# A change to a kernel

A Trainium2 kernel in Tile. Each change is traced through the code before it is run; then its result is given, and at the end why.

## The inputs

The reference program's inputs, by name, type and shape:

~~~text
x: float32 [8, 128, 64, 64]
L0_conv_off_w: float32 [27, 128, 3, 3]
L0_conv_off_b: float32 [27]
L0_conv_w: float32 [128, 128, 3, 3]
L0_conv_b: float32 [128]
L0_conv_gamma: float32 [128]
L0_conv_beta: float32 [128]
L1_conv_gate_w: float32 [4, 128]
L1_conv_gate_b: float32 [4]
L1_conv_gate_bias: float32 [4]
L1_conv_expert_w: float32 [4, 128, 128, 3, 3]
L1_conv_expert_b: float32 [4, 128]
L1_conv_shared_w: float32 [128, 128, 3, 3]
L1_conv_shared_b: float32 [128]
~~~

## The kernel

This version passes the check below. Parts that the changes do not touch are left out, as marked.

~~~python
from contextlib import ExitStack
import concourse.bass as bass
import concourse.tile as tile
from concourse import mybir
from concourse._compat import with_exitstack
from concourse.masks import make_identity
F32 = mybir.dt.float32
I32 = mybir.dt.int32
AF = mybir.ActivationFunctionType
ALU = mybir.AluOpType
AX = mybir.AxisListType
PSUM = bass.MemoryType.PSUM
DRAM = bass.MemoryType.DRAM
P = 128
H = W = 64
HW = H * W
HP = WP = H + 2
TAPS = 9
NT = HW // P
CH = 512
NCH = HW // CH
TPC = CH // P
TH = NT // 2
NQ = HP * WP // P
TQ = 4
MARGIN = WP + 1
NE = 4
TOPK = 2
GN_EPS = 1e-5
BN_EPS = 1e-5
REACH = 2
NR = 2 * REACH + 1
T = 4
Q = T + 2 * REACH
HALF = Q * Q
NCOL = 15
NROW = H // T
NB = NROW // 2
GT = 3
NGR = NCOL // GT
M = 3 * T
WB = W + 2
ROWPAD = REACH
NQI = H + 2 * ROWPAD
XSTEP = TAPS * T
YSTEP = TAPS * W
GROW = NR * YSTEP
BLOCK = "block"
OFF_AT = 16
XROW = (NCOL + 1) * T * XSTEP
PLANE = 3 * WB
ROW = 3 * PLANE
# ... lines 53 to 71 left out
):
    nc = tc.nc
    B = x.shape[0]
    const = ctx.enter_context(tc.tile_pool(name="const", bufs=1))
    small = ctx.enter_context(tc.tile_pool(name="small", bufs=2))
    dram = ctx.enter_context(tc.tile_pool(name="dram", bufs=1, space=DRAM))
    gsel = const.tile([P, 32, 4], F32, name="gsel")
# ... lines 79 to 88 left out
    nhalf = const.tile([P, 1], F32, name="nhalf")
    nc.gpsimd.memset(nhalf, -0.5)
    db_sb = const.tile([P, 1], F32, name="db_sb")
    gamma_sb = const.tile([P, 1], F32, name="gamma_sb")
    beta_sb = const.tile([P, 1], F32, name="beta_sb")
    ydram = [dram.tile([P, HW], F32, name=f"yd{b}") for b in range(B)]
    ymv = const.tile([P, 2], F32, name="ymv")
    def rsqrt(dst, var, eps):
        ve = small.tile([P, 1], F32, name="ve")
        nc.vector.tensor_scalar(ve, var, eps, None, ALU.add)
        nc.gpsimd.tensor_tensor(dst, ve, nhalf, ALU.pow)
    def group_affine(ps_s, stats, scale=None, shift=None):
        mv = small.tile([P, 2], F32, name="mv")
        nc.vector.bn_aggr(mv, stats)
        pm = ps_s.tile([P, 4], F32, name="pm", tag="pss")
        nc.tensor.matmul(pm[:, 0:1], lhsT=gsel, rhs=mv[:, 0:1], start=True, stop=True)
        d = small.tile([P, 1], F32, name="d")
        nc.vector.tensor_tensor(d, mv[:, 0:1], pm[:, 0:1], ALU.subtract)
        e = small.tile([P, 1], F32, name="e")
        nc.vector.scalar_tensor_tensor(e, d, d, mv[:, 1:2], ALU.mult, ALU.add)
        pv = ps_s.tile([P, 4], F32, name="pv", tag="pss")
        nc.tensor.matmul(pv[:, 0:1], lhsT=gsel, rhs=e, start=True, stop=True)
        gm = small.tile([P, 1], F32, name="gm")
        nc.vector.tensor_tensor(gm, mv[:, 0:1], d, ALU.subtract)
        if scale is None:
            scale = small.tile([P, 1], F32, name="scale")
            shift = small.tile([P, 1], F32, name="shift")
        rsqrt(scale, pv[:, 0:1], GN_EPS)
        nc.vector.scalar_tensor_tensor(shift, gm, -1.0, scale, ALU.mult, ALU.mult)
        pooled = small.tile([P, 1], F32, name="pooled")
        nc.vector.tensor_tensor(pooled, d, scale, ALU.mult)
        return scale, shift, pooled
    def clear_border(t):
        nc.gpsimd.memset(t[:, 0, :], 0.0)
        nc.gpsimd.memset(t[:, HP - 1, :], 0.0)
        nc.gpsimd.memset(t[:, 1 : HP - 1, 0:1], 0.0)
        nc.gpsimd.memset(t[:, 1 : HP - 1, WP - 1 : WP], 0.0)
    def padded(pool, name):
        t = pool.tile([P, HP, WP], F32, name=name)
        clear_border(t)
        return t
    rowwise = [dram.tile([H, 27, W], F32, name=f"rowwise{b}") for b in range(B)]
    colwise = [dram.tile([TAPS, W, H], F32, name=f"colwise{b}") for b in range(B)]
    tables_y, tables_x = (
        [dram.tile([n], F32, name=f"tab{a}{i}") for i in range(2)]
# ... lines 134 to 136 left out
    steps = const.tile([P, NR], F32, name="steps")
    for r in range(NR):
        nc.gpsimd.memset(steps[:, r : r + 1], float(REACH - r))
    ones_r = const.tile([P, 1], F32, name="ones_r")
# ... lines 141 to 143 left out
    most = const.tile([P, B], F32, name="most")
    pads = [const.tile([P, NQI, W], F32, name=f"pad{i}") for i in range(2)]
    count_i = const.tile([1, 1], I32, name="count_i")
    def dense():
        with ExitStack() as st:
            st.enter_context(tc.manual_schedule())
            a1 = st.enter_context(tc.tile_pool(name="d1", bufs=1))
            a2 = st.enter_context(tc.tile_pool(name="d2", bufs=2))
            a3 = st.enter_context(tc.tile_pool(name="d3", bufs=2))
            a6 = st.enter_context(tc.tile_pool(name="d6", bufs=4))
            ps_c = st.enter_context(tc.tile_pool(name="ps_c", bufs=1, space=PSUM))
            ps_q = st.enter_context(tc.tile_pool(name="ps_q", bufs=3, space=PSUM))
            ps_y = st.enter_context(tc.tile_pool(name="ps_y", bufs=1, space=PSUM))
            picked = [a1.tile([P, NCOL, 2, Q, Q], F32, name=f"picked{i}") for i in range(2)]
# ... lines 158 to 160 left out
            offw_sb = a1.tile([P, TAPS, 32], F32, name="offw_sb")
            nc.gpsimd.memset(offw_sb[:, :, 27:32], 0.0)
            offu_sb = [a1.tile([P, 3, 32], F32, name=f"offu_sb{i}") for i in range(2)]
            offv_sb = a1.tile([P, 3, 32], F32, name="offv_sb")
# ... lines 165 to 167 left out
            offb_sb = a1.tile([P, 1], F32, name="offb_sb")
            nc.gpsimd.memset(offb_sb, 0.0)
            ident = a1.tile([P, P], F32, name="ident")
# ... lines 171 to 175 left out
            nudge = a1.tile([P, 2], F32, name="nudge")
# ... lines 177 to 185 left out
            place_i = a1.tile([P, 2], I32, name="place_i")
            place = a1.tile([P, 2], F32, name="place")
            beside = a1.tile([P, 1], F32, name="beside")
# ... lines 189 to 203 left out
            combos = [a1.tile([P, H // 2, W], F32, name=f"combo{i}") for i in range(2)]
# ... lines 205 to 210 left out
            x_wts = [a1.tile([P, XROW], F32, name=f"xwts{i}") for i in range(3)]
            y_wts = [a1.tile([P, T, 3, W, 3], F32, name=f"ywts{i}") for i in range(2)]
            for t in y_wts:
                nc.gpsimd.memset(t, 0.0)
            samples = [a1.tile([P, 31, 3, WB], F32, name=f"samples{i}") for i in range(2)]
            dw_sb = a1.tile([P, TAPS, P], F32, name="dw_sb")
            ystats = a1.tile([P, B, NB + 1, 6], F32, name="ystats")
            ymvs = a1.tile([P, B, 2], F32, name="ymvs")
            count_f = a1.tile([1, 1], F32, name="count_f")
            nc.scalar.activation(count_f, nhalf[0:1], AF.Sigmoid)
            xts, ss, late = {}, {}, []
            bands = [(b, j) for b in range(B) for j in range(NB)]
            def pause(n):
                for _ in range(n):
                    yield
            def load_quarter(b, q):
                if b >= B:
                    return
                rows = slice(16 * q, 16 * q + 16)
                nc.sync.dma_start(
                    out=pads[b % 2][:, ROWPAD + 16 * q : ROWPAD + 16 * q + 16],
                    in_=x[b].rearrange("c (h w) -> c h w", w=W)[:, rows],
                )
            def chunks(b):
                return [
                    pads[b % 2][:, ROWPAD + 8 * c : ROWPAD + 8 * c + 8].rearrange(
                        "p h w -> p (h w)"
                    )
                    for c in range(NCH)
                ]
            means = {}
            def statistics(b):
                if b >= B:
                    return
                stats = small.tile([P, NCH, 6], F32, name="stats")
                for c, part in enumerate(chunks(b)):
                    nc.vector.bn_stats(stats[:, c, :], part)
                    if c == NCH - 1:
                        means[b] = small.tile([P, 2], F32, name="mv")
                        nc.vector.bn_aggr(means[b], stats)
                    yield
            def tables(b):
                if b == B:
                    return
                pad = pads[b % 2]
                part = chunks(b)
                mv = means.pop(b)
                yield BLOCK
                pm = ps_c.tile([P, CH], F32, name="pm", tag="pc")
                nc.tensor.matmul(pm[:, 0:1], lhsT=gsel, rhs=mv[:, 0:1], start=True, stop=True)
                yield from pause(2)
                d = small.tile([P, 1], F32, name="d")
                nc.vector.tensor_tensor(d, mv[:, 0:1], pm[:, 0:1], ALU.subtract)
                ev = small.tile([P, 1], F32, name="e")
                nc.vector.scalar_tensor_tensor(ev, d, d, mv[:, 1:2], ALU.mult, ALU.add)
                gm = small.tile([P, 1], F32, name="gm")
                nc.vector.tensor_tensor(gm, mv[:, 0:1], d, ALU.subtract)
                yield BLOCK
                pv = ps_c.tile([P, CH], F32, name="pv", tag="pc")
                nc.tensor.matmul(pv[:, 0:1], lhsT=gsel, rhs=ev, start=True, stop=True)
                yield from pause(2)
                ve = small.tile([P, 1], F32, name="ve")
                nc.vector.tensor_scalar(ve, pv[:, 0:1], GN_EPS, None, ALU.add)
                yield from pause(3)
                scale = small.tile([P, 1], F32, name="scale")
                nc.gpsimd.tensor_tensor(scale, ve, nhalf, ALU.pow)
                yield from pause(8)
                shift = small.tile([P, 1], F32, name="shift")
                nc.vector.scalar_tensor_tensor(shift, gm, -1.0, scale, ALU.mult, ALU.mult)
                yield
                for c in range(NCH):
                    if c in (0, 2, 4, 6) and (b or c < 6):
                        nc.scalar.activation(
                            part[c], part[c], AF.Identity, bias=shift, scale=scale
                        )
                    else:
                        nc.vector.tensor_scalar(part[c], part[c], scale, shift, ALU.mult, ALU.add)
                        yield from pause(2)
                yield from pause(2)
                om = a1.tile([P, 2, HW // 4], F32, name="om", tag="om")
                omr = om[:, 0]
                omc = om[:, 1].rearrange("p (w h) -> p w h", w=W)
                two = omr.rearrange("p (t i w) -> p t i w", i=2, w=W)
                even, odd = two[:, :, 0], two[:, :, 1]
                def combine(j):
                    lo, hi, op = (
                        (0, 2, ALU.subtract), (1, 2, ALU.add), (2, 1, ALU.subtract),
                        (1, 3, ALU.subtract),
                    )[j]
                    for half in range(2):
                        rows = [
                            pad[:, ROWPAD - 1 + H // 2 * half + i :][:, 0 : H // 2 : 2]
                            for i in (lo, hi)
                        ]
                        n = H // 4
                        (nc.vector if b or j == 1 or half == 0 else nc.gpsimd).tensor_tensor(
                            combo_of[j][:, half * n : half * n + n], *rows, op
                        )
                        yield from pause(2)
                combo_of = {1: combos[0], 2: combos[1], 0: combos[0], 3: combos[1]}
                weight_of = {
                    0: offw_sb[:, 0:3], 1: offu_sb[0], 2: offu_sb[1], 3: offw_sb[:, 6:9]
                }
                pcs = {}
                def tap(j, kx):
                    if kx == 1 and b:
                        pcs[j] = ps_c.tile([P, CH], F32, name="pc", tag="pc")
                    elif kx == 1:
                        pcs[j] = ps_q.tile([P, 2, CH], F32, name="pq")[:, 0]
                    lo, hi = max(0, 1 - kx), min(W, W + 1 - kx)
                    for q in range(4):
                        nc.tensor.matmul(
                            pcs[j][32 * q : 32 * q + 32].rearrange("p (h w) -> p h w", w=W)[
                                :, :, lo:hi
                            ],
                            lhsT=weight_of[j][:, kx],
                            rhs=combo_of[j][:, 8 * q : 8 * q + 8, lo + kx - 1 : hi + kx - 1],
                            start=(kx == 1), stop=(kx == 2),
                            skip_group_check=True,
                        )
                def taken(j):
                    return pcs.pop(j).rearrange("p (t w) -> p t w", w=W)
                def block(j):
                    yield BLOCK
                    for kx in (1, 0, 2):
                        tap(j, kx)
                    yield from pause(2)
                quad = omr.rearrange("p (t i w) -> p i t w", i=4, w=W)
                halves = [(t[:, 0 : H // 4], t[:, H // 4 :]) for t in combos]
                def row(k):
                    return pad[:, ROWPAD - 1 + k :][:, 0 : H - 3 : 4]
                def mix(out, a, times, c):
                    if times in (1, -1):
                        op = ALU.add if times == 1 else ALU.subtract
                        nc.vector.tensor_tensor(out, c, a, op)
                    else:
                        nc.vector.scalar_tensor_tensor(out, a, float(times), c, ALU.mult, ALU.add)
                def combine_pair(n):
                    lo, hi = halves[n % 2]
                    for args in (
                        (
                            (lo, row(2), -4, row(4)), (hi, row(1), -4, row(3)),
                            (lo, hi, 1, lo), (hi, hi, -2, lo),
                        ),
                        (
                            (lo, row(2), -1, row(4)), (hi, row(1), -1, row(3)),
                            (lo, hi, 2, lo), (hi, hi, -4, lo),
                        ),
                        (
                            (lo, row(2), -1.25, row(0)), (lo, row(4), 0.25, lo),
                            (hi, row(3), -5, row(5)), (hi, row(1), 4, hi),
                        ),
                    )[n]:
                        mix(*args)
                        yield from pause(1 if n else 2)
                def pair(n):
                    yield BLOCK
                    pc = ps_c.tile([P, CH], F32, name="pc", tag="pc")
                    for i, j in enumerate(((1, 2), (3, 4), (0, 5))[n]):
                        weight = quad_of[j]
                        for kx in (1, 0, 2):
                            lo, hi = max(0, 1 - kx), min(W, W + 1 - kx)
                            for q in range(4):
                                nc.tensor.matmul(
                                    pc[32 * q : 32 * q + 32, CH // 2 * i : CH // 2 * (i + 1)]
                                    .rearrange("p (h w) -> p h w", w=W)[:, :, lo:hi],
                                    lhsT=weight[:, kx],
                                    rhs=halves[n % 2][i][
                                        :, 4 * q : 4 * q + 4, lo + kx - 1 : hi + kx - 1
                                    ],
                                    start=(kx == 1), stop=(kx == 2),
                                    skip_group_check=True,
                                )
                    pcs[n] = pc.rearrange("p (i t w) -> p i t w", i=2, w=W)
                    yield from pause(2)
                if b == 0:
                    for j in (1, 2):
                        yield from combine(j)
                    yield from block(1)
                    nc.scalar.activation(even, taken(1), AF.Identity, bias=offb_sb)
                    yield from combine(0)
                    yield from block(2)
                    yield from combine(3)
                    m2 = taken(2)
                    nc.vector.tensor_tensor(odd, even, m2, ALU.subtract)
                    nc.vector.tensor_tensor(even, even, m2, ALU.add)
                    yield from block(0)
                    nc.vector.tensor_tensor(even, even, taken(0), ALU.add)
                    yield from block(3)
                    nc.vector.tensor_tensor(odd, odd, taken(3), ALU.subtract)
                    yield
                else:
                    yield from combine_pair(0)
                    yield from combine_pair(1)
                    yield from pair(0)
                    first, second = pcs[0][:, 0], pcs[0][:, 1]
                    nc.scalar.activation(quad[:, 0], first, AF.Identity, bias=offb_sb)
                    yield from combine_pair(2)
                    nc.vector.tensor_tensor(quad[:, 1], quad[:, 0], second, ALU.subtract)
                    nc.vector.tensor_tensor(quad[:, 0], quad[:, 0], second, ALU.add)
                    yield from pair(1)
                    first, second = pcs[1][:, 0], pcs[1][:, 1]
                    nc.scalar.copy(quad[:, 3], first)
                    yield from pause(2)
                    nc.vector.tensor_tensor(quad[:, 2], quad[:, 3], second, ALU.add)
                    nc.vector.tensor_tensor(quad[:, 3], quad[:, 3], second, ALU.subtract)
                    yield from pair(2)
                    first, second = pcs[2][:, 0], pcs[2][:, 1]
                    for at, a, times, c in (
                        (0, 2, 1, 0), (2, 2, 3, 0), (1, 3, 2, 1), (3, 3, 6, 1),
                    ):
                        mix(quad[:, at], quad[:, a], times, quad[:, c])
                    nc.vector.tensor_tensor(quad[:, 0], quad[:, 0], first, ALU.add)
                    nc.vector.tensor_tensor(quad[:, 3], quad[:, 3], second, ALU.add)
                    yield
                by_rows = omr.rearrange("p (h w) -> p h w", w=W)
                turned = omc.rearrange("p w h -> p h w")
                for half in (slice(0, H // 8), slice(H // 8, H // 4)):
                    yield from pause(2)
                    if b or half.start == 0:
                        nc.scalar.copy(turned[:, half], by_rows[:, half])
                    else:
                        nc.vector.tensor_copy(turned[:, half], by_rows[:, half])
                yield from pause(4)
                for j in range(4):
                    (nc.sync if b or j % 2 == 0 else nc.scalar).dma_start(
                        out=rowwise[b][H // 4 * j : H // 4 * (j + 1)].rearrange("h s w -> s h w"),
                        in_=omr[32 * j : 32 * j + 27].rearrange("p (h w) -> p h w", w=W),
                    )
                for j in range(4):
                    (nc.sync if b or j % 2 else nc.gpsimd).dma_start(
                        out=colwise[b][:, :, H // 4 * j : H // 4 * (j + 1)],
                        in_=omc[32 * j + 9 : 32 * j + 18],
                    )
                if b == 0:
                    for g in range(2):
                        pick(g)
                nc.vector.tensor_reduce(
                    most[:, b : b + 1], omr, AX.X, ALU.max, apply_absolute_value=True
                )
                yield from pause(16)
                by_row = rowwise[b].rearrange("h (t k u) w -> h t k (u w)", t=3, k=3)
                by_column = []
                def turned_in(engine, k, outs, parts, v):
                    parts = slice(W + parts.start, W + parts.stop)
                    engine.dma_start(
                        out=raw_off[parts, v, 0].rearrange("p (u h) -> p u h", u=3),
                        in_=colwise[b][k::3].rearrange("s w h -> w s h")[outs],
                    )
                for k in range(3):
                    lo, hi = max(0, k - 1), min(H, H + k - 1)
                    places = [(slice(lo, hi), slice(lo + 1 - k, hi + 1 - k), k)]
                    if k == 2:
                        places.append((slice(0, 1), slice(0, 1), 0))
                    if k == 0:
                        places.append((slice(H - 1, H), slice(H - 1, H), 2))
                    for outs, parts, v in places:
                        nc.sync.dma_start(out=raw_off[parts, v], in_=by_row[outs, 0::2, k])
                        by_column.append((k, outs, parts, v))
                for k, *where in by_column:
                    turned_in(nc.sync if b or k == 0 else nc.gpsimd, k, *where)
                yield from pause(50)
                def moved(side, t, *dims):
                    one = raw_off[sides[side], 0, t, 0:1]
                    step = {"v": [6 * W, 3], "j": [1, W], "u": [W + 1, 3]}
                    return bass.AP(
                        tensor=one.tensor, offset=one.offset - 1,
                        ap=[list(one.ap[0])] + [step[d] for d in dims],
                    )
                def store_x(j0, j1, engine):
                    for w, n, slot in ((0, 2, NCOL * T), (W - 2, 2, NCOL * T + 2), (2, NCOL * T, 0)):
                        engine.dma_start(
                            out=bass.AP(
                                tensor=x_table[b].tensor,
                                offset=x_table[b].offset + j0 * XROW + slot * XSTEP,
                                ap=[[XSTEP, n], [XROW, j1 - j0], [1, XSTEP]],
                            ),
                            in_=dist[W + w : W + w + n, j0 * XSTEP : j1 * XSTEP].rearrange(
                                "p (j k) -> p j k", k=XSTEP
                            ),
                        )
                by_y, by_mask = (
                    t.rearrange("p (v j u) -> p v j u", v=3, u=3) for t in (dist[sides[0]], mask)
                )
                by_x = dist[sides[1]].rearrange("p (j u v) -> p j u v", v=3, u=3)
                def nudged(parts):
                    for i in range(2):
                        one = raw_off[parts, 2 * i, 0]
                        nc.vector.tensor_scalar(one, one, nudge[parts, i : i + 1], None, ALU.add)
                def distances_y():
                    nc.vector.tensor_copy(by_y, moved(0, 0, "v", "j", "u"))
                    nc.vector.tensor_copy(by_y[:, :, 0, 0], raw_off[sides[0], :, 0, 2 * W])
                    nc.vector.tensor_copy(by_y[:, :, W - 1, 2], raw_off[sides[0], :, 0, W - 1])
                def distances_x():
                    for out_, in_ in (
                        (by_x, moved(1, 0, "j", "u", "v")),
                        (by_x[:, 0, 0], raw_off[sides[1], :, 0, 2 * W]),
                        (by_x[:, W - 1, 2], raw_off[sides[1], :, 0, W - 1]),
                    ):
                        nc.vector.tensor_scalar(out_, in_, in_tile, None, ALU.add)
                if b:
                    nudged(slice(0, P))
                    distances_y()
                    yield from pause(2)
                    distances_x()
                    store_x(0, NROW // 2, nc.sync)
                    store_x(NROW // 2, NROW, nc.sync)
                    yield from pause(2)
                else:
                    nudged(sides[0])
                    distances_y()
                work = a1.tile([P, NR, YSTEP], F32, name="work", tag="om")
                one_of = lambda i: work[0:W, i]
                def tent(i):
                    nc.scalar.activation(
                        one_of(i), dist[0:W], AF.Abs, bias=steps[0:W, i : i + 1]
                    )
                    yield
                    nc.scalar.activation(one_of(i), one_of(i), AF.Relu, bias=1.0, scale=-1.0)
                def other_tent(i):
                    at, d = REACH - i, dist[0:W]
                    nc.vector.tensor_scalar(
                        one_of(i), d, -1.0, float(1 - at), ALU.mult, ALU.add
                    )
                    nc.vector.scalar_tensor_tensor(
                        one_of(i), d, float(1 + at), one_of(i), ALU.add, ALU.min
                    )
                    nc.vector.tensor_scalar(one_of(i), one_of(i), 0.0, None, ALU.max)
                for out_, in_ in (
                    (by_mask, moved(0, 1, "v", "j", "u")),
                    (by_mask[:, :, 0, 0], raw_off[sides[0], :, 1, 2 * W]),
                    (by_mask[:, :, W - 1, 2], raw_off[sides[0], :, 1, W - 1]),
                ):
                    nc.scalar.activation(out_, in_, AF.Sigmoid)
                yield from pause(2)
                def store_y(i, n, rows=slice(0, H)):
                    nc.sync.dma_start(
                        out=bass.AP(
                            tensor=y_table[b].tensor,
                            offset=y_table[b].offset + rows.start * GROW + i * YSTEP,
                            ap=[[GROW, rows.stop - rows.start], [1, n * YSTEP]],
                        ),
                        in_=work[rows, i : i + n].rearrange("p i n -> p (i n)"),
                    )
                def masked(i):
                    nc.vector.tensor_tensor(work[0:W, i], work[0:W, i], mask, ALU.mult)
                if b:
                    for i in range(NR):
                        yield from tent(i)
                        yield from pause(2)
                        masked(i)
                        yield from pause(2)
                    store_y(0, NR)
                    return
                for i in (3, 4):
                    other_tent(i)
                nudged(sides[1])
                distances_x()
                store_x(0, 2, nc.gpsimd)
                load_x(0, nc.gpsimd)
                for i in (0, 1, 2):
                    for _ in tent(i):
                        pass
                soon = slice(0, 4 * T)
                for i in (3, 0, 4, 1, 2):
                    masked(i)
                    store_y(i, 1, soon)
                for _ in pixels(0):
                    pass
                for k in range(2 * T):
                    load_y(0, k, nc.scalar if k in (1, 4, 7) else nc.sync)
                for _ in statistics(1):
                    pass
                for slots in ((NCOL * T, XROW // XSTEP), (0, 12), (12, 36), (36, NCOL * T)):
                    spread(0, slots)
                store_x(2, 6, nc.gpsimd)
                store_x(6, NROW, nc.sync)
                store_y(0, NR, slice(4 * T, H))
            def load_y(g, k, engine):
                if g >= len(bands):
                    return
                b, j = bands[g]
                h, r = divmod(k, T)
                at = HALF * h + r * Q
                engine.dma_start(
                    out=y_wts[g % 2][at : at + NR * Q, r].rearrange("p a b c -> p (a b c)"),
                    in_=bass.AP(
                        tensor=y_table[b].tensor,
                        offset=y_table[b].offset + (2 * T * j + k) * GROW,
                        ap=[[YSTEP, NR], [0, Q], [1, YSTEP]],
                    ),
                )
            def load_x(g, engine):
                if g >= len(bands):
                    return
                b, j = bands[g]
                for h in range(2):
                    engine.dma_start(
                        out=x_wts[g % 3][HALF * h : HALF * h + HALF],
                        in_=bass.AP(
# ... lines 611 to 615 left out
            def spread(g, slots=(0, XROW // XSTEP), steps_=(0, 1)):
                if g >= len(bands):
                    return
                part = x_wts[g % 3][:, slots[0] * XSTEP : slots[1] * XSTEP]
                if 0 in steps_:
                    nc.scalar.activation(part, part, AF.Abs, bias=column)
                if 1 in steps_:
                    nc.vector.tensor_scalar(part, part, -1.0, 0.0, ALU.add, ALU.min)
            def pick(g):
                b, j = bands[g]
                for h in range(2):
                    one = pads[b % 2][:, 2 * T * j + T * h : 2 * T * j + T * h + 1, 0:1]
                    nc.vector.tensor_copy(
                        picked[g % 2][:, :, h],
                        bass.AP(
                            tensor=one.tensor, offset=one.offset,
                            ap=[list(one.ap[0]), [T, NCOL], [W, Q], [1, Q]],
                        ),
                    )
            def pixels(g):
                xts[g] = a2.tile([P, NCOL, P], F32, name="xt")
                for c0 in range(0, NCOL, 4):
                    n = min(4, NCOL - c0)
                    pt = ps_c.tile([P, 4, P], F32, name="pt", tag="pc")
# ... lines 640 to 647 left out
            def width(q):
                return GT * T + 2 * (q in (0, NGR - 1))
            def weights(n, engine=nc.vector):
# ... lines 651 to 653 left out
                s = a6.tile([P, M, 3 * (GT * T + 2)], F32, name="s")
# ... lines 655 to 668 left out
            def sample(n):
                g, q = divmod(n, NGR)
                s, wide = ss.pop(n), 3 * width(q)
                pq = ps_q.tile([P, 2, CH], F32, name="pq")
# ... lines 673 to 686 left out
                one = t[:, 6:7, 0, 0:1]
                first = 0 if q == 0 else 2 + GT * T * q
                nc.scalar.copy(
                    bass.AP(
# ... lines 691 to 698 left out
            def close(g):
# ... lines 700 to 706 left out
                if j == NB - 1:
                    nc.vector.tensor_copy(t[:, 30, :, inner], t[:, 29, :, inner])
                else:
                    nc.vector.tensor_copy(
                        samples[(g + 1) % 2][:, 2:6, :, inner], t[:, 26:30, :, inner]
                    )
            def conv(g):
                b, j = bands[g]
                o = 2 * T * j - 1
                spans = (
                    [(0, 7)] if j == 0 else [(o, 8)] if j < NB - 1 else [(o, 5), (o + 5, 4)]
                )
                for e, (o, n) in enumerate(spans):
                    py = ps_y.tile([P, CH], F32, name="py")[:, 0 : n * W]
# ... lines 721 to 730 left out
                    y = a3.tile([P, CH], F32, name="y")[:, 0 : n * W]
# ... lines 732 to 751 left out
            def reach():
                near = a1.tile([P, B], F32, name="near")
                nc.vector.tensor_scalar(near, most, float(REACH), None, ALU.is_lt)
                pn = ps_c.tile([P, CH], F32, name="pn", tag="pc")[:, 0:B]
                nc.tensor.matmul(pn[0:1], lhsT=ones_r, rhs=near, start=True, stop=True)
                nc.vector.tensor_reduce(count_f, pn[0:1], AX.X, ALU.add)
                nc.vector.tensor_copy(count_i, count_f)
# ... lines 759 to 779 left out
            AHEAD = 3
            for n in range(AHEAD):
                weights(n, nc.vector if n < AHEAD - 1 else nc.gpsimd)
            HALVES = (0, 32), (32, 64)
            load_x(1, nc.gpsimd)
# ... lines 785 to 789 left out
            PIXELS, BLOCKS, SPREAD = (0, 1, 5, 6), (2, 3, 4, 7), (1, 3, 5, 7)
            def quad_weights():
                v0, v1, v2, v3, v4, v5 = quad_of
                nc.vector.tensor_tensor(v2, v0, v5, ALU.add)
                nc.vector.tensor_tensor(v1, v2, v3, ALU.add)
                nc.vector.tensor_tensor(v2, v2, v3, ALU.subtract)
                nc.vector.scalar_tensor_tensor(v4, v5, 4.0, v0, ALU.mult, ALU.add)
                nc.vector.scalar_tensor_tensor(v3, v3, 2.0, v4, ALU.mult, ALU.add)
                nc.vector.scalar_tensor_tensor(v4, v4, 2.0, v3, ALU.mult, ALU.subtract)
                for v, n in ((v1, -6.0), (v2, -6.0), (v3, 24.0), (v4, 24.0)):
                    nc.scalar.activation(v, v, AF.Copy, scale=1.0 / n)
            def put_off():
                for f, *args in late:
                    f(*args)
                late.clear()
            def tick():
                nonlocal asked
                if not asked:
                    asked = next(made, None) == BLOCK
            for g in range(len(bands) + 1):
                b, j = bands[g] if g < len(bands) else (B, 0)
                if j == NB - 2:
                    for _ in made:
                        pass
                    asked, made, means_of = True, iter(()), statistics(b + 2)
                turned = pixels(g + 1) if g + 1 < len(bands) else iter(())
                for q in range(NGR):
                    if g < len(bands):
# ... lines 818 to 825 left out
                    if q == 1:
                        put_off()
                taps = conv(g - 1) if g else iter(())
                twice = 2 if g and bands[g - 1][1] == NB - 1 else 1
                for done, _ in enumerate(taps):
                    part, odd = divmod(done, twice)
# ... lines 832 to 841 left out
                    if odd == 0 and part in BLOCKS and asked:
                        asked = False
                        tick()
                    for _ in range(3 + (g < NB) if twice == 1 else 1 + done % 2):
                        tick()
                    if odd == 0 and part == 4:
# ... lines 848 to 871 left out
            mstats = a1.tile([P, 6], F32, name="mstats")
            nc.vector.bn_stats(mstats, ymvs[:, :, 0])
            vsum = a1.tile([P, 1], F32, name="vsum")
# ... lines 875 to 879 left out
    def general():
        with ExitStack() as st:
            a1 = st.enter_context(tc.tile_pool(name="g1", bufs=1))
            a2 = st.enter_context(tc.tile_pool(name="g2", bufs=2))
            gp = st.enter_context(tc.tile_pool(name="gp", bufs=8))
            ap4 = st.enter_context(tc.tile_pool(name="ap4", bufs=4))
            gdram = st.enter_context(tc.tile_pool(name="gdram", bufs=1, space=DRAM))
            ps_s = st.enter_context(tc.tile_pool(name="ps_s", bufs=1, space=PSUM))
            ps_o = st.enter_context(tc.tile_pool(name="ps_o", bufs=1, space=PSUM))
            ps_x = st.enter_context(tc.tile_pool(name="ps_x", bufs=1, space=PSUM))
            ps_t = st.enter_context(tc.tile_pool(name="ps_t", bufs=2, space=PSUM))
            ps_y = st.enter_context(tc.tile_pool(name="ps_y", bufs=2, space=PSUM))
            ystats = a1.tile([P, B * NCH, 6], F32, name="ystats")
            ident = a1.tile([P, P], F32, name="ident")
            make_identity(nc, ident)
            offw_sb = a1.tile([P, TAPS, 27], F32, name="offw_sb")
# ... lines 896 to 900 left out
            base = a1.tile([P, NT, 27], F32, name="base")
            gi = a1.tile([P, NT, 3, 3], I32, name="gi", tag="fl_i")
            bb = a1.tile([P, 27], F32, name="bb")
# ... lines 904 to 910 left out
            gj = a1.tile([P, NT, 3, 3], I32, name="gj", tag="fl_i")
# ... lines 912 to 921 left out
            tables = [gdram.tile([MARGIN + HP * WP, 4 * P], F32, name=f"table{i}") for i in range(2)]
            views = [t.rearrange("r (s c) -> r s c", c=P) for t in tables]
            rest = HP * WP - NQ * P
            zeros = a1.tile([MARGIN, P], F32, name="zeros")
# ... lines 926 to 934 left out
            dw_sb = a1.tile([P, TAPS, P], F32, name="dw_sb")
            nc.sync.dma_start(out=dw_sb, in_=dw)
            def prepare(b, made):
# ... lines 938 to 941 left out
                stats = small.tile([P, NCH, 6], F32, name="stats")
# ... lines 943 to 949 left out
                wts = a2.tile([P, NT, TAPS, 4], F32, name="wts")
                idx = a2.tile([P, NT, TAPS], I32, name="idx")
                for h in range(2):
                    po = ps_o.tile([P, TH, 27], F32, name="po")
                    for c in range(TH // TPC):
                        pc = ps_o.tile([27, CH], F32, name="pc")
# ... lines 956 to 965 left out
                        oc = a2.tile([27, CH], F32, name="oc", bufs=1)
# ... lines 967 to 973 left out
                    om = a1.tile([P, TH, 27], F32, name="om")
# ... lines 975 to 979 left out
                    fl_i = a1.tile([P, TH, 18], I32, name="fl_i")
                    nc.vector.tensor_copy(fl_i, pos)
                    fl = a1.tile([P, TH, 18], F32, name="fl")
                    nc.vector.tensor_copy(fl, fl_i)
                    up = a1.tile([P, TH, 18], F32, name="up")
# ... lines 985 to 989 left out
                    lin = a1.tile([P, TH, TAPS], F32, name="lin")
# ... lines 991 to 994 left out
                    wy = a1.tile([P, TH, 18], F32, name="wy")
                    nc.vector.tensor_tensor(wy[:, :, 0:9], up[:, :, 0:9], msk, ALU.mult)
                    nc.vector.tensor_tensor(wy[:, :, 9:18], pos[:, :, 0:9], msk, ALU.mult)
                    for s in range(4):
                        dy, dx = divmod(s, 2)
                        nc.vector.tensor_tensor(
                            wts[:, ts, :, s],
                            wy[:, :, 9 * dy : 9 * dy + 9],
                            (pos if dx else up)[:, :, 9:18],
                            ALU.mult,
                        )
# ... lines 1006 to 1008 left out
                for q in range(0, NQ, TQ):
                    n = min(TQ, NQ - q)
                    tq = a2.tile([P, TQ, P], F32, name="tq")
                    for q4 in range(0, n, 4):
                        n4 = min(4, n - q4)
                        px = ps_x.tile([P, 4, P], F32, name="px")
# ... lines 1015 to 1025 left out
            def sample(b, wts, idx, between):
                for g in range(NCH):
                    py = ps_y.tile([P, CH], F32, name="py")
                    for k in range(TAPS):
                        pt = ps_t.tile([P, TPC, P], F32, name="pt")
                        for j in range(TPC):
                            t = g * TPC + j
                            quad = gp.tile([P, 4 * P], F32, name="quad")
# ... lines 1034 to 1039 left out
                            acc = ap4.tile([P, P], F32, name="acc")
# ... lines 1041 to 1049 left out
                        val = ap4.tile([P, CH], F32, name="val", bufs=2)
# ... lines 1051 to 1054 left out
                    y = a2.tile([P, CH], F32, name="yg")
# ... lines 1056 to 1063 left out
            for b in range(B):
                between = prepare(b + 1, made) if b + 1 < B else iter(())
                sample(b, *made.pop(b), between)
                for _ in between:
                    pass
            nc.vector.bn_aggr(ymv, ystats)
    def layer1():
        yscale = small.tile([P, 1], F32, name="yscale", bufs=1)
        rsqrt(yscale, ymv[:, 1:2], BN_EPS)
        nc.vector.tensor_tensor(yscale, yscale, gamma_sb, ALU.mult)
        yshift = small.tile([P, 1], F32, name="yshift", bufs=1)
        nc.vector.tensor_tensor(yshift, ymv[:, 0:1], yscale, ALU.mult)
        nc.vector.tensor_tensor(yshift, beta_sb, yshift, ALU.subtract)
        with ExitStack() as st:
            st.enter_context(tc.manual_schedule())
            b1 = st.enter_context(tc.tile_pool(name="b1", bufs=1))
            b2 = st.enter_context(tc.tile_pool(name="b2", bufs=2))
            ps_s = st.enter_context(tc.tile_pool(name="ps_s", bufs=1, space=PSUM))
            ps_m = st.enter_context(tc.tile_pool(name="ps_m", bufs=7, space=PSUM))
            NG = 4
            TR = H // 2 // NG
            ident = b1.tile([P, P], F32, name="ident")
# ... lines 1086 to 1090 left out
            lower = b1.tile([P, NE, NE], F32, name="lower")
# ... lines 1092 to 1099 left out
            x1s = inside[0], b1.tile([P, HW], F32, name="x1")
            xts = inside[1], b1.tile([P, HW], F32, name="xt")
            def load(b):
                if b >= B:
                    return
                x1, xt = x1s[b % 2], xts[b % 2]
                for q in range(4):
                    part = slice(q * HW // 4, (q + 1) * HW // 4)
                    nc.sync.dma_start(out=x1[:, part], in_=ydram[b][:, part])
                    nc.sync.dma_start(out=xt[:, part], in_=x[b, :, part])
                loaded[b] = x1, xt
            load(0)
            sw_sb = b1.tile([P, TAPS, P], F32, name="sw_sb")
            ew_sb = b1.tile([P, NE, TAPS, P], F32, name="ew_sb")
            gw_sb = b1.tile([P, NE], F32, name="gw_sb")
            gb_sb = b1.tile([P, NE], F32, name="gb_sb")
            gbias_sb = b1.tile([P, NE], F32, name="gbias_sb")
            eb_sb = b1.tile([P, NE], F32, name="eb_sb")
            sb_sb = b1.tile([P, 1], F32, name="sb_sb")
# ... lines 1119 to 1129 left out
            def prepare(b, made):
                x1, xt = loaded.pop(b)
                stats = small.tile([P, NCH, 6], F32, name="stats")
                for c in range(NCH + 2):
                    if c < NCH:
                        y = x1[:, c * CH : (c + 1) * CH]
                        nc.scalar.activation(y, y, AF.Relu, bias=yshift, scale=yscale)
                        adder = nc.gpsimd if b or c % 2 == 0 else nc.vector
                        adder.tensor_tensor(y, y, xt[:, c * CH : (c + 1) * CH], ALU.add)
                    if c > 1:
# ... lines 1140 to 1143 left out
                mv = small.tile([P, 2], F32, name="mv")
                nc.vector.bn_aggr(mv, stats)
                yield
                pm = ps_s.tile([P, 4], F32, name="pm", tag="pss")
                nc.tensor.matmul(pm[:, 0:1], lhsT=gsel, rhs=mv[:, 0:1], start=True, stop=True)
                yield
                d = small.tile([P, 1], F32, name="d")
                nc.vector.tensor_tensor(d, mv[:, 0:1], pm[:, 0:1], ALU.subtract)
                ev = small.tile([P, 1], F32, name="e")
                nc.vector.scalar_tensor_tensor(ev, d, d, mv[:, 1:2], ALU.mult, ALU.add)
                gm = small.tile([P, 1], F32, name="gm")
                nc.vector.tensor_tensor(gm, mv[:, 0:1], d, ALU.subtract)
                yield
                pv = ps_s.tile([P, 4], F32, name="pv", tag="pss")
                nc.tensor.matmul(pv[:, 0:1], lhsT=gsel, rhs=ev, start=True, stop=True)
                yield
                scale = small.tile([P, 1], F32, name="scale")
                rsqrt(scale, pv[:, 0:1], GN_EPS)
                yield
                shift = small.tile([P, 1], F32, name="shift")
                nc.vector.scalar_tensor_tensor(shift, gm, -1.0, scale, ALU.mult, ALU.mult)
                pooled = small.tile([P, 1], F32, name="pooled")
                nc.vector.tensor_tensor(pooled, d, scale, ALU.mult)
                inv = small.tile([P, 1], F32, name="inv")
                nc.vector.reciprocal(inv, scale)
                def normalise(c):
                    nc.scalar.activation(
                        pad2[:, 1 + 8 * c : 9 + 8 * c, 1 : W + 1],
                        x1[:, c * CH : (c + 1) * CH].rearrange("p (h w) -> p h w", w=W),
                        AF.Identity, bias=shift, scale=scale,
                    )
                yield
                pg = ps_s.tile([P, NE], F32, name="pg", tag="pss")
# ... lines 1177 to 1181 left out
                score = small.tile([P, NE], F32, name="score")
# ... lines 1183 to 1186 left out
                biased = small.tile([P, NE], F32, name="biased")
# ... lines 1188 to 1190 left out
                ahead = small.tile([P, NE, NE], F32, name="ahead")
                nc.vector.tensor_tensor(ahead, others, mine, ALU.is_equal)
                nc.vector.tensor_tensor(ahead, ahead, lower, ALU.mult)
                more = small.tile([P, NE, NE], F32, name="more")
# ... lines 1195 to 1198 left out
                rank = small.tile([P, NE], F32, name="rank")
                nc.vector.tensor_reduce(rank, ahead, AX.X, ALU.add)
                wd = small.tile([P, NE], F32, name="wd")
# ... lines 1202 to 1204 left out
                tot = small.tile([P, 1], F32, name="tot", bufs=1)
# ... lines 1206 to 1208 left out
                mb = small.tile([P, NE], F32, name="mb", bufs=1)
                nc.vector.tensor_tensor(mb, eb_sb, wd, ALU.mult)
                bmix = small.tile([P, 1], F32, name="bmix")
# ... lines 1212 to 1215 left out
                vs = [b1.tile([P, 4 * TR, WP], F32, name="v", bufs=6) for _ in range(NG)]
                def transform(g, which, engine):
# ... lines 1218 to 1222 left out
                    elif which == 2:
                        engine.tensor_tensor(v[:, 3 * TR :], even, odd, ALU.subtract)
                    else:
                        engine.tensor_tensor(
                            v[:, 0 : 2 * TR], pad2[:, r : r + 2 * TR],
                            pad2[:, r + 2 : r + 2 * TR + 2], ALU.subtract,
                        )
                wmix = b2.tile([P, 3, 3, P], F32, name="wmix")
                u1 = b2.tile([P, 3, P], F32, name="u1")
                u2 = b2.tile([P, 3, P], F32, name="u2")
                if b == 0:
# ... lines 1234 to 1236 left out
                    transform(0, 2, nc.gpsimd)
                for kx in range(3) if b == 0 else (slice(0, 3),):
                    part = wmix[:, :, kx]
                    for e in range(NE):
                        nc.vector.scalar_tensor_tensor(
                            part, experts[:, e, :, kx], wd[:, e : e + 1],
                            part if e else shared[:, :, kx], ALU.mult, ALU.add,
                        )
                        if b:
# ... lines 1246 to 1269 left out
            for b in range(B):
                load(b + 2)
                ahead_of = prepare(b + 1, made) if b + 1 < B else iter(())
                vs, us, bmix = made.pop(b)
                for g in range(NG):
                    yo = b2.tile([P, TR, 2, W], F32, name="yo")
                    part = {}
                    def collect(j, pc, g=g, b=b, yo=yo, part=part, bmix=bmix):
                        if j == 1:
                            part["t"] = b2.tile([P, TR, W], F32, name="t1")
                            nc.scalar.activation(part["t"], pc, AF.Identity, bias=bmix, scale=0.5)
                        elif j == 2:
                            for name, sign in (("s", 0.5), ("d", -0.5)):
                                part[name] = b2.tile([P, TR, W], F32, name=name + "12")
# ... lines 1284 to 1286 left out
                        elif j == 0:
                            nc.vector.tensor_tensor(yo[:, :, 0], pc, part["s"], ALU.add)
                        else:
                            nc.vector.tensor_tensor(yo[:, :, 1], part["d"], pc, ALU.subtract)
                            n = 2 * TR * W
# ... lines 1292 to 1295 left out
                    def product(j, kx, pc):
                        rows = {
                            0: slice(0, 2 * TR, 2), 1: slice(2 * TR, 3 * TR),
                            2: slice(3 * TR, 4 * TR), 3: slice(1, 2 * TR, 2),
                        }[j]
                        nc.tensor.matmul(
                            pc, lhsT=us[j][:, kx], rhs=vs[g][:, rows, kx : kx + W],
                            start=(kx == 0), stop=(kx == 2),
                        )
                    order = (1, 2, 0, 3)
                    pcs = {}
                    if b == g == 0:
                        pcs = {j: ps_m.tile([P, TR, W], F32, name="pc") for j in order}
# ... lines 1309 to 1311 left out
                    for j in order:
                        pc = pcs.get(j)
                        if pc is None:
                            pc = ps_m.tile([P, TR, W], F32, name="pc")
# ... lines 1316 to 1321 left out
                        if b == 0:
                            next(first, None)
                        for _ in range(3 if j == 3 else 2):
                            next(ahead_of, None)
                for _ in ahead_of:
# ... lines 1327 to 1335 left out
def kernel(**inputs):
# ... lines 1337 to 1364 left out
    for name, v in laid:
        v = _np.ascontiguousarray(v)
        arrays[f"in_{name}_dram"] = v
        args.append(
            nc.dram_tensor(
# ... lines 1370 to 1372 left out
    args.append(
        nc.dram_tensor(
# ... lines 1375 to 1382 left out
~~~

## The check

Each version is built for the chip and then run in the instruction-level simulator with its race detector on. The run must end, and the outputs must be finite and agree with the reference within bounds. A version can fail by a data race, a semaphore race, a deadlock, NaN or inf, wrong values, a read of memory that it has not written, or a refusal by the build. The simulator fills memory that was never written with NaN and refuses most reads of bytes that still belong to an earlier tile. Tile gives a tile its slot at its first write; tiles of one tag take their slots in the order in which the code first writes them, while other ready work may be reordered; a deadlock over slots is found when the kernel is built. The race detector takes semaphore waits and drains, with what follows from them, as order. Queue order serves between TensorE's matmuls and transposes, except in the row-tile case below; on another engine it does not order a compute instruction's write after an earlier compute instruction's read, whatever the distance. It also counts as data races, when nothing orders them, two engines on one PSUM bank and 32-partition quadrant, reads included; two matmuls from different row tiles of one tiling mode into one bank and quadrant; and two Pool instructions in which different Q7 cores both read or both write the same 16 partitions, the cores being counted from each operand's start partition. A wait on an engine's compute instruction covers its earlier compute instructions. Most reads of SBUF or PSUM bytes last written under another tensor's name are refused, padding included.

## Change 1, to the kernel above

~~~diff
--- before.py
+++ after.py
@@ -362,7 +362,7 @@
                         ),
                     )[n]:
                         mix(*args)
-                        yield from pause(1 if n else 2)
+                        yield from pause((2, 1, 1 + (b > 1))[n])
                 def pair(n):
                     yield BLOCK
                     pc = ps_c.tile([P, CH], F32, name="pc", tag="pc")
@@ -469,7 +469,7 @@
                         by_column.append((k, outs, parts, v))
                 for k, *where in by_column:
                     turned_in(nc.sync if b or k == 0 else nc.gpsimd, k, *where)
-                yield from pause(50)
+                yield from pause(50 if b < 2 else 59)
                 def moved(side, t, *dims):
                     one = raw_off[sides[side], 0, t, 0:1]
                     step = {"v": [6 * W, 3], "j": [1, W], "u": [W + 1, 3]}
~~~

### Trace

1. Hunks, in order.
 - Hunk 1, `combine_pair`: the pause after each `mix` is 2, 1, and now `1 + (b > 1)` for n = 0, 1, 2. For b = 0 the path is unused, and b = 1 is unchanged. For b ≥ 2, the four mixes of n = 2 yield 8 times instead of 4. These mixes work on `halves[0]` (`combos[0]`), but the yields also lie inside the life of the `ps_c` tile, tag "pc".
 - Hunk 2: `pause(50)` becomes 59 for b ≥ 2, before `moved` and the `dist`, `mask` and `work` steps.
 No operand, shape or address changes.

2. Hunk 2. Do nine later yields let `load_x` or `load_y` read tables before they are stored? At `j == NB - 2` the driver runs `for _ in made: pass`, so whatever remains is issued there. The earlier writes of `raw_off` and the later reads keep their order inside one generator. `load_x`'s body and its driver calls are partly left out. No PSUM tile spans this pause: `pair(2)` is consumed before it. The printed lines show no fault here.

3. Hunk 1, SBUF side. Is `combos[0]` overwritten while `pair(0)` reads it? `combine_pair(2)` follows `pair(0)` in program order before and after, and Tile tracks the write after the read. Extra yields only place other work between. This closes.

4. Hunk 1, PSUM side. For b ≥ 1 the order is `yield from pair(0)`, `nc.scalar.activation(quad[:, 0], first, ...)`, `yield from combine_pair(2)`, then two DVE operations reading `second`. Both halves belong to one `pc` from `ps_c`, which has `bufs=1`. `pixels` writes `pt` with the same tag "pc". Can a `pt` now fall between `pair(0)` and the read of `second`?

5. Tick counts. `3 + (g < NB)` gives 3 ticks per part where g ≥ NB; with `twice == 2`, `1 + done % 2` gives 1 + 2 = 3 as well. A BLOCK part adds one tick. After the BLOCK resumes:
 - tick 1: matmuls, first yield; tick 2: second yield;
 - tick 3: activation on `first`, mix 0;
 - before: mixes 1, 2, 3 at ticks 4, 5, 6, read of `second` at tick 7;
 - after: mixes at ticks 5, 7, 9, read of `second` at tick 11.
 From BLOCK part p, ticks 1–4 fall in p, 5–7 in p+1, 8–10 in p+2, and 11 in p+3. Before, the read closed in p+1; now it is in p+3.

6. Against `PIXELS = (0, 1, 5, 6)` and `BLOCKS = (2, 3, 4, 7)`: four pixel parts match the four `c0` groups of `pixels`. From p = 2, tick 11 is in part 5; from 3, in part 6; from 4, part 5 comes at once; from 7, parts 0 and 1 of the next band intervene if a span has nine parts, one per tap. The pixel call itself is in the left-out lines 832–841, ahead of the ticks in the loop body.

7. Does the old schedule really avoid this overlap? Assume nine parts and the first BLOCK (`pm`) at part 2. For b ≥ 3, `pv` is at part 3, and 37 ticks later `pair(0)` asks: 4 + 3·11 = 37, so part 14, which is part 5 of the next band. For b ≥ 3 it gets part 7; the old tick 7 is the last one of part 8. `pair(1)` then gets part 2, with its second read in part 3; `pair(2)` gets part 4 and reads at tick 3. For b ≥ 3 no pixel part is crossed. For b = 1, with 4 ticks, `pair(0)` gets part 2 and reads in part 3. The old counts fit the gaps exactly for b ≥ 3.

8. What follows from the crossing? Under `manual_schedule`, `pt` is written first on TensorE while `pc` still has a DVE read later in the code. The sole slot cannot go to `pt` until that read is done. If work ahead of that read on its own engine waits for `pt`, slot and order wait on each other. TensorE's own queue cannot pass it under `manual_schedule`. Whether the scheduler could move the DVE read ahead is not printed.

9. Would it instead be a race or stale data? Tile holds the first write of `pt` for the slot's release, so the old bytes are not overwritten early. The arithmetic is unaltered, so wrong values do not follow.

10. Forecast. The change acts only with three or more images, which its `b > 1` branches presuppose. Hunk 2 shows no fault. Hunk 1 stretches the single `pc` slot from p+1 to p+3, across a pixel part from every BLOCK part if the hidden lines call `pixels` before the ticks. The first failure expected is a slot deadlock found at the build; the unseen driver lines leave doubt.

Verdict before the run: it deadlocks (chance of passing: 27 in 100).

### Result

The version deadlocked.

~~~text
DeadlockException: Deadlock detected!
Tile pt_1703 (needed by I-1704, InstMatmult from kernel.py::641) is waiting for a slot of tag 'pc' of pool 'ps_c' (bufs=1); all of that tag's slots are held by pc_1668.
If the tiles on a line above must be live at the same time, raise bufs= for their tag or give some of them another tag.
  line 1378, in kernel: with _tile.TileContext(nc) as tc:
~~~

## Trying a fix

Steps 4, 5 and 8 found this: `pt_1703`, needed by `I-1704`, waits for the one "pc" slot of `ps_c`; `pc_1668` is likely `pair(0)`'s tile. Reading `second` ahead of `combine_pair(2)` shortens that hold at its source and keeps both new pauses.

~~~diff
--- before.py
+++ after.py
@@ -406,7 +406,7 @@
                     first, second = pcs[0][:, 0], pcs[0][:, 1]
                     nc.scalar.activation(quad[:, 0], first, AF.Identity, bias=offb_sb)
-                    yield from combine_pair(2)
                     nc.vector.tensor_tensor(quad[:, 1], quad[:, 0], second, ALU.subtract)
                     nc.vector.tensor_tensor(quad[:, 0], quad[:, 0], second, ALU.add)
+                    yield from combine_pair(2)
                     yield from pair(1)
                     first, second = pcs[1][:, 0], pcs[1][:, 1]
~~~

Both reads of `second` now fall at tick 3, inside the BLOCK part. `combine_pair(2)` touches neither `quad` nor PSUM, so values stay. The remaining risk is `pair(1)`, which reads at tick 5 and, to stay clear of the pixel parts at three ticks per part, must not start in part 4. Asked at tick 11, it gets part 7 from parts 2 and 3, and part 2 from parts 4 and 7, if three ticks and nine parts hold. The left-out driver lines keep some doubt. Chance of passing: 85 in 100.

The patched version passed the check.

The run confirms that reading `second` ahead of `combine_pair(2)` ends the slot deadlock; the patched version was not run on a chip. It cures the fault and keeps both pauses, giving up only the placement of the mixes before these reads. Undoing the n = 2 pause was another place to mend it, and was not tried. "must not start in part 4" rests on left-out driver lines, as do the part counts; `pause(59)` was not tested alone.

## Why change 1 failed

The rule comes from the message and the printed `bufs=1`: under `manual_schedule` no use of a tile in a single slot may stand, on its engine, behind work that waits for the first write of the next tile of that tag. In the kernel before the change, the single pause after each of the n = 2 mixes put the reads of `second` at tick 7.

On a chip. The build stops while the instructions are being ordered, so no program exists and nothing reaches a chip.

The trace in hindsight. Step 5 decided it, with step 6 placing the pixel parts; the message then confirmed the slot deadlock of step 8. The 37 ticks of step 7 and ticks 7 and 11 of step 5 hold on a recount.

Steps 6 and 7 rested on assumptions: nine parts to a band, the first BLOCK at part 2, no other ticks between bands, and `pixels` called before the ticks in left-out lines. The result settles that a `pt` falls inside the life of a `pc`, and that the scheduler does not move the reads ahead to escape. Which part it was stays open. The patched version keeps `pause(50 if b < 2 else 59)`, so step 2's finding of no fault there stands beside the new order, though not for that line alone.

To carry over. When a change adds yields to a generator interleaved with other work under `manual_schedule`, count the ticks from the first write to the last use of each tile in a `bufs=1` tag, and check that no other tile of that tag is first written in between, or else that the last use does not stand, on its engine, behind work that waits for that tile.
